# A change to a kernel

A Trainium2 kernel in raw Bass. Each change is traced through the code before it is run; then its result is given, and at the end why.

## The inputs

From the reference program:

~~~python
kernel_name = 'mk_gnn_preln_d1_gnn_r8_a29f98'
_drawn_inputs = setup_inputs
def setup_inputs(seed: int=0):
    np.random.seed(seed)
    _w = jnp.asarray
    def _rec_inputs():
        import jax
        import jax.numpy as jnp
        _gk = jax.random.key(seed)
        x = -8.776e-05 + 1 * jax.random.normal(jax.random.fold_in(_gk, 1), (6250, 256), jnp.float32)
        _s = jax.random.randint(jax.random.fold_in(_gk, 2), (100000,), 0, 6250, jnp.int32)
        _d = jax.random.randint(jax.random.fold_in(_gk, 3), (100000,), 0, 6250, jnp.int32)
        _loop = jnp.arange(6250, dtype=jnp.int32)
        src = jnp.concatenate([_s, _d, _loop])
        dst = jnp.concatenate([_d, _s, _loop])
        _o = jnp.argsort(dst, stable=True)
        src = src[_o]
        dst = dst[_o]
        edge_attr_128 = -0.000128692 + 0.999872 * jax.random.normal(jax.random.fold_in(_gk, 11), (206250, 128), jnp.float32)
        return (x, src, dst, edge_attr_128)
    x, src, dst, edge_attr_128 = _rec_inputs()
    def _L0_gnn_setup():
        import jax, jax.numpy as jnp
        import numpy as np
        N_NODES = 2500
        N_EDGES = 40000
        NODE_DIM = 256
        EDGE_DIM = 128
        key = jax.random.key(seed)
        ks = jax.random.split(key, 10)
        s_n = 1.0 / np.sqrt(NODE_DIM)
        s_e = 1.0 / np.sqrt(EDGE_DIM)
        return {'node_features': jax.random.normal(ks[0], (N_NODES, NODE_DIM), jnp.float32), 'edge_features': jax.random.normal(ks[1], (N_EDGES, EDGE_DIM), jnp.float32), 'edge_indices': jax.random.randint(ks[2], (N_EDGES, 2), 0, N_NODES, jnp.int64), 'W_node': jax.random.uniform(ks[3], (NODE_DIM, NODE_DIM), jnp.float32, -s_n, s_n), 'b_node': jax.random.uniform(ks[4], (NODE_DIM,), jnp.float32, -s_n, s_n), 'W_edge': jax.random.uniform(ks[5], (EDGE_DIM, NODE_DIM), jnp.float32, -s_e, s_e), 'b_edge': jax.random.uniform(ks[6], (NODE_DIM,), jnp.float32, -s_e, s_e), 'W_out': jax.random.uniform(ks[7], (NODE_DIM, NODE_DIM), jnp.float32, -s_n, s_n), 'b_out': jax.random.uniform(ks[8], (NODE_DIM,), jnp.float32, -s_n, s_n)}
    _L0_gnn_all = _L0_gnn_setup()
    _L0_gnn_in = {k: v for k, v in _L0_gnn_all.items() if k in ('W_node', 'b_node', 'W_edge', 'b_edge', 'W_out', 'b_out')}
    del _L0_gnn_all
    return {'x': x, 'src': src, 'dst': dst, 'edge_attr_128': edge_attr_128, 'L0_gnn_W_node': _L0_gnn_in['W_node'], 'L0_gnn_b_node': _L0_gnn_in['b_node'], 'L0_gnn_W_edge': _L0_gnn_in['W_edge'], 'L0_gnn_b_edge': _L0_gnn_in['b_edge'], 'L0_gnn_W_out': _L0_gnn_in['W_out'], 'L0_gnn_b_out': _L0_gnn_in['b_out']}
def setup_inputs(seed=0):
    import zlib
    import numpy as np
    out = dict(_drawn_inputs(seed))
    spreads = {}
    factors = {}
    for name, (base, spread) in spreads.items():
        noise = np.random.default_rng([zlib.crc32(name.encode()), seed]).standard_normal(out[name].shape)
        drawn = base * np.exp(spread * noise) if base else spread * noise
        out[name] = jnp.asarray(drawn.astype(out[name].dtype))
    for name, factor in factors.items():
        out[name] = (out[name] * factor).astype(out[name].dtype)
    return out
~~~

## The kernel

This version passes the check below. Parts that the changes do not touch are left out, as marked.

~~~python
import numpy as np
def gnn_program(nc, x, src, dst, edge_attr, w_node, b_node, w_edge, b_edge, w_out, b_out, out):
    import concourse.bass as bass
    from concourse import mybir
    from contextlib import ExitStack
    F32, BF16, I32 = mybir.dt.float32, mybir.dt.bfloat16, mybir.dt.int32
    ALU = mybir.AluOpType
    ACT = mybir.ActivationFunctionType
    AX = mybir.AxisListType
    P = 128
    N, D = x.shape
    E, K = edge_attr.shape
    H = D // P
    EPS = 1e-5
    TPG = 8
    GE = TPG * P
# ... lines 17 to 23 stand in the diff
    NPAIR = NT // 2
# ... lines 25 to 36 stand in the diff
        def sb(name, shape, dt=F32):
            return ctx.enter_context(nc.sbuf_tensor(name, shape, dt))
        def ps(name, shape, dt=F32):
            return ctx.enter_context(nc.psum_tensor(name, shape, dt))
        def sem(name):
            return ctx.enter_context(nc.semaphore(name))
        node_table = nc.dram_tensor("node_table", (N, D), F32, kind="Internal").ap()
        x_sb = sb("x_sb", [P, NQ * 4 * D])
        aggT = sb("aggT", [P, H, AW])
        gathered = sb("gathered", [P, 2, TPG, D])
        h_sb = gathered[:, :, 0:4, :]
# ... lines 48 to 62 stand in the diff
        ident = sb("ident", [P, P])
        iota_w = sb("iota_w", [P, BW])
        ones = sb("ones", [P, P])
# ... lines 66 to 73 stand in the diff
        mv = sb("mv", [P, 2, 4, 2])
        std = sb("std", [P, 2, 4])
        rstd = sb("rstd", [P, 2, 4])
        nmr = sb("nmr", [P, 2, 4])
        farmax = sb("farmax", [P, 1])
        farmax1 = sb("farmax1", [1, 1])
        far_flag = sb("far_flag", [1, 1], I32)
        redo_flag = sb("redo_flag", [1, 1], I32)
        s_idx = sb("s_idx", [P, 3], I32)
        s_f = sb("s_f", [P, 8])
        ps_T = [ps(f"ps_T{i}", [P, 4, P]) for i in range(2)]
        ps_E = [ps(f"ps_E{i}", [P, 2, D]) for i in range(2)]
        ps_A = [ps(f"ps_A{i}", [P, H, 256]) for i in range(2)]
        ps_B = [ps(f"ps_B{i}", [P, BW]) for i in range(2)]
        consts_set = sem("consts_set")
        ident_zero = sem("ident_zero")
        wn_loaded = sem("wn_loaded")
# ... lines 91 to 98 stand in the diff
        farmax_ready = sem("farmax_ready")
        flag_ready = sem("flag_ready")
# ... lines 101 to 113 left out
        idx_staged = sem("idx_staged")
        gather_turn = sem("gather_turn")
        vector_turn = sem("vector_turn")
        rows_landed = [[sem(f"rows_landed{s}{h}") for h in range(2)] for s in range(2)]
# ... lines 118 to 124 stand in the diff
        flushed = sem("flushed")
        g_go = sem("g_go")
# ... lines 127 to 153 left out
        FIRST = 0
        node_pairs_total = NPAIR + 1
        def xt(t, n=1):
            return x_sb[:, bass.ds(t * D, n * D)]
        def rows_of(ap, first, tiles):
            return ap[bass.ds(first * P, tiles * P), :].rearrange("(t p) d -> p t d", p=P)
# ... lines 160 to 183 stand in the diff
                sp.wait_ge(node_copied, v + 1)
                sp.dma_start(rows_of(node_table, 2 * v, 2), msg[:, u % 2, :, :]).then_inc(node_stored[u % 2], 16)
            for u in range(4):
                store_pair(0, u)
            with sp.Fori(1, NPAIR // 4) as i:
                for u in range(4):
                    store_pair(i, u)
            sp.wait_ge(node_copied, NPAIR + 1)
            sp.dma_start(node_table[N - NTAIL:N, :], msg[0:NTAIL, 0, 0, :]).then_inc(node_stored[0], 16)
# ... lines 193 to 204 stand in the diff
            sp.dma_start(e_sb[tp:tp + 1, 1, 0:tr * K], edge_attr[E - tr:E, :].rearrange("(p j) k -> p (j k)", p=1)
                         ).then_inc(e_loaded[1], 16)
# ... lines 207 to 226 stand in the diff
            sp.dma_start(out[N - NTAIL:N, :], msg[0:NTAIL, 0, 0, :]).then_inc(last_stored, 16)
            sp.wait_ge(last_stored, 32)
        @block.gpsimd
        def _(pool):
            def load_x(i, z):
# ... lines 232 to 260 stand in the diff
            def gather(i, s, tiles=TPG):
                pool.wait_ge(idx_staged, 2 * i + s + 1)
                pool.sem_inc(gather_turn, 1)
                for j in range(tiles):
                    pool.indirect_dma_start(out=gathered[:, s, j, :], out_offset=None, in_=node_table,
                                            in_offset=bass.IndirectOffsetOnAxis(ap=src_stage[:, s, j:j + 1], axis=0)
                                            ).then_inc(rows_landed[s][j // 4], 16)
            gather(0, 0)
            gather(0, 1)
            with pool.Fori(1, IT - 1) as i:
                gather(i, 0)
                gather(i, 1)
            gather(IT - 1, 0)
            gather(IT - 1, 1, TT)
            pool.wait_ge(flag_ready, 1)
            flag = pool.value_load(far_flag[0:1, 0:1], min_val=0, max_val=N)
            with pool.If(flag > 0):
                def gather_tile(tau):
                    pool.wait_ge(g_loaded, 64 * (tau + 1))
# ... lines 280 to 286 left out
        def _(act):
# ... lines 288 to 290 left out
            def normalise(i, z):
# ... lines 292 to 295 left out
                for t in range(4):
                    last = nc.scalar.activation(h_sb[:, z, t, :], xt(4 * w + t), ACT.Relu,
                                                bias=nmr[:, z, t:t + 1], scale=rstd[:, z, t:t + 1])
                last.then_inc(h_ready, 1)
            def copy_hT(i, u):
                v = 4 * i + u
                act.wait_ge(h_turned, v + 1)
                if not (isinstance(i, int) and i == FIRST and u < 2):
                    act.wait_ge(node_mm, v - 1)
                nc.scalar.copy(eT_sb[:, u % 2, :, :], ps_T[u % 2][:]).then_inc(hT_ready, 1)
            def node_iteration(i):
                for z in range(2):
                    nz, ni = (1, i) if z == 0 else (0, i + 1)
                    copy_hT(i, 2 * z)
# ... lines 310 to 316 stand in the diff
            with act.Fori(1, NPAIR // 4) as i:
                node_iteration(i)
            act.wait_ge(h_turned, NPAIR + 1)
            act.wait_ge(node_mm, NPAIR - 1)
            nc.scalar.copy(eT_sb[:, 0, 0:H, :], ps_T[0][:, 0:H, :]).then_inc(hT_ready, 1)
            def copy_eT(i, u):
                k = 4 * i + u
                act.wait_ge(e_turned, k + 1)
                if isinstance(i, int) and i == FIRST and u < 2:
# ... lines 326 to 328 left out
                nc.scalar.copy(eT_sb[:, u % 2, :, :], ps_T[u % 2][:]).then_inc(eT_ready, 1)
            def copies(lo, hi):
                with act.Fori(lo, hi) as i:
                    for u in range(4):
                        copy_eT(i, u)
            for u in range(4):
                copy_eT(0, u)
# ... lines 336 to 342 stand in the diff
                copies(b * 4 + 1, b * 4 + 4)
                act.wait_ge(out_ready, b)
                act.dma_start(rows_of(out, 2 * b - 4, 2), out_sb[:]).then_inc(out_stored, 16)
            for u in range(3):
                copy_eT(IT - 1, u)
            act.wait_ge(flag_ready, 1)
            flag = act.value_load(far_flag[0:1, 0:1], min_val=0, max_val=N)
            with act.If(flag > 0):
                with act.Fori(0, -(-E // P)) as tau:
                    act.wait_ge(g_eT, tau + 1)
                    nc.scalar.copy(eT_sb[:, 0, 0, :], ps_T[0][:, 0, :]).then_inc(g_eTc, 1)
            act.wait_ge(last_go, 1)
            redo = act.value_load(redo_flag[0:1, 0:1], min_val=0, max_val=N)
            with act.If(redo > 0):
                with act.Fori(0, EARLY) as v:
                    act.wait_ge(redo_go, v + 1)
                    nc.scalar.copy(aT_sb[:].rearrange("p h t n -> p h (t n)"),
                                   aggT[:, :, bass.ds(v * PER, PER)]).then_inc(redo_aT, 1)
# ... lines 361 to 363 left out
            nc.scalar.copy(aT_sb[:].rearrange("p h t n -> p h (t n)"),
                           aggT[:, :, EARLY * PER:(EARLY + 1) * PER]).then_inc(last_aT, 1)
# ... lines 366 to 371 stand in the diff
                if not (isinstance(i, int) and i == FIRST):
                    dve.wait_ge(std_done, w - 1)
                for t in range(4):
                    last = nc.vector.bn_stats(stat[:, z, t, :], xt(4 * w + t))
                last.then_inc(stats_done, 1)
                dve.wait_ge(stats_done, w + 1)
                dve.sem_inc(vector_turn, 1)
                for t in range(4):
                    last = nc.vector.bn_aggr(mv[:, z, t, :], stat[:, z, t, :])
                last.then_inc(moments_done, 1)
                dve.wait_ge(std_done, w + 1)
                if not (isinstance(i, int) and i == FIRST):
# ... lines 384 to 386 left out
                nc.vector.scalar_tensor_tensor(out=nmr[:, z, :], in0=mv[:, z, :, 0], scalar=-1.0, in1=rstd[:, z, :],
                                               op0=ALU.mult, op1=ALU.mult).then_inc(scale_ready, 1)
            def copy_nodes(i, u):
                v = 4 * i + u
                dve.wait_ge(node_mm, v + 1)
                if not (isinstance(i, int) and i == FIRST and u < 2):
                    dve.wait_ge(node_stored[u % 2], 16 * (2 * i + u // 2))
                nc.vector.tensor_tensor(msg[:, u % 2, :, :], ps_E[u % 2][:], bias2[:, 0, :, :], ALU.add
                                        ).then_inc(node_copied, 1)
            def node_iteration(i):
                for z in range(2):
                    nz, ni = (1, i) if z == 0 else (0, i + 1)
# ... lines 399 to 406 stand in the diff
                node_iteration(i)
# ... lines 408 to 489 stand in the diff
            def residual(summed, k, tile_sum, x_tiles, bias, result, ready):
                nc.vector.tensor_tensor(tile_sum, tile_sum, x_tiles, ALU.add).then_inc(summed, 1)
                dve.wait_ge(summed, k)
                nc.vector.tensor_tensor(result, tile_sum, bias, ALU.add).then_inc(ready, 1)
            def pair_residual(summed, k, v, ready):
                residual(summed, k, ps_B[0][:], xt(2 * v, 2), bias2[:, 2, :, :].rearrange("p t d -> p (t d)"),
                         out_sb[:].rearrange("p t d -> p (t d)"), ready)
            def block_of_iterations(b):
                edge_iterations(b * 4, b * 4 + 3)
                dve.wait_ge(out_mm, b)
                if not isinstance(b, int):
# ... lines 501 to 504 left out
            edge_iterations(1, 8)
            block_of_iterations(2)
# ... lines 507 to 526 stand in the diff
                        done[0] += 1
                        ins.then_inc(g_chain, 1)
                        dve.wait_ge(g_chain, CH * tau + done[0])
                    dve.wait_ge(g_loaded, 64 * (tau + 1))
                    link(nc.vector.tensor_copy(s_f[:, 0:2], s_idx[:, 1:3]))
                    link(nc.vector.tensor_tensor(s_f[:, 2:3], s_f[:, 0:1], s_f[:, 1:2], ALU.subtract))
                    link(nc.vector.tensor_scalar(s_f[:, 3:4], s_f[:, 2:3], 0.0, float(WIN - 1), ALU.max, ALU.min))
                    link(nc.vector.tensor_tensor(s_f[:, 3:4], s_f[:, 3:4], s_f[:, 2:3], ALU.not_equal))
                    link(nc.vector.tensor_scalar(s_f[:, 4:5], s_f[:, 0:1], 1.0, s_f[:, 3:4], ALU.add, ALU.mult))
# ... lines 536 to 547 stand in the diff
                        dve.wait_ge(g_sel, 2 * k + 2)
                        dve.wait_ge(g_sum, k + 1)
                        for h in range(H):
                            last = nc.vector.tensor_tensor(aggT[:, h, bass.ds(b * BW, BW)], aggT[:, h, bass.ds(b * BW, BW)],
                                                           ps_B[h][:], ALU.add)
                        last.then_inc(g_add, 1)
                        dve.wait_ge(g_add, k + 1)
                    link(nc.vector.memset(s_idx[:, 0:1], 0))
                    link(nc.vector.memset(s_idx[:, 1:2], -1))
                    nc.vector.sem_inc(g_go, 1)
                nc.vector.sem_inc(g_go, 1)
                with dve.Fori(0, -(-E // P)) as tau:
                    far_tile(tau)
# ... lines 561 to 576 left out
        def _(pe):
            def turn_h(i, u):
# ... lines 579 to 583 left out
                for t in range(2):
                    for h in range(H):
                        last = nc.tensor.transpose(ps_T[u % 2][:, 2 * t + h, :],
                                                   h_sb[:, u // 2, 2 * (u % 2) + t, h * P:(h + 1) * P], ident[:])
                last.then_inc(h_turned, 1)
            def node_product(i, u, tiles=2):
                v = 4 * i + u
                pe.wait_ge(hT_ready, v + 1)
                if not (isinstance(i, int) and i == FIRST and u < 2):
                    pe.wait_ge(node_copied, v - 1)
                for t in range(tiles):
                    for h in range(H):
                        last = nc.tensor.matmul(ps_E[u % 2][:, t, :], eT_sb[:, u % 2, 2 * t + h, :], wn_sb[:, h, :],
                                                start=(h == 0), stop=(h == H - 1))
                last.then_inc(node_mm, 1)
            def node_iteration(i):
                for z in range(2):
                    turn_h(i, 2 * z)
# ... lines 602 to 609 stand in the diff
            pe.wait_ge(h_ready, NQ)
            pe.wait_ge(hT_ready, NPAIR - 1)
            for h in range(H):
# ... lines 613 to 620 stand in the diff
                if u % 2 == 0:
                    if isinstance(i, int) and i == IT - 1 and s == 1:
                        pe.wait_ge(e_loaded[s], 16 * (i + 2))
                    else:
                        pe.wait_ge(e_loaded[s], 16 * (i + 1))
                if isinstance(i, int) and i == FIRST and u < 2:
                    pe.wait_ge(hT_ready, NPAIR + 1)
                else:
                    pe.wait_ge(eT_ready, k - 1)
                for t in range(4):
                    j = 4 * (u % 2) + t
                    last = nc.tensor.transpose(ps_T[u % 2][:, t, :], e_sb[:, s, j * K:(j + 1) * K], ident[:])
                last.then_inc(e_turned, 1)
            def edge_product(i, u, r):
                m = 8 * i + 2 * u + r
                if r == 0:
                    pe.wait_ge(eT_ready, 4 * i + u + 1)
                if isinstance(i, int) and i == FIRST and u == 0:
# ... lines 639 to 673 stand in the diff
            def out_product(sums, turned, tiles=2):
                for t in range(tiles):
                    for h in range(H):
                        last = nc.tensor.matmul(sums[:, t * D:(t + 1) * D], turned(h, t), wo_sb[:, h, :],
# ... lines 678 to 683 stand in the diff
            with pe.Fori(2, NBLK) as b:
                edge_iterations(b * 4, b * 4 + 2)
                pe.wait_ge(aT_ready, b - 1)
                pe.wait_ge(out_ready, b - 1)
# ... lines 688 to 694 stand in the diff
            pe.wait_ge(flag_ready, 1)
            flag = pe.value_load(far_flag[0:1, 0:1], min_val=0, max_val=N)
            with pe.If(flag > 0):
                with pe.Fori(0, -(-E // P)) as tau:
# ... lines 699 to 711 stand in the diff
            with pe.If(redo > 0):
                with pe.Fori(0, EARLY) as v:
                    pe.wait_ge(redo_aT, v + 1)
                    out_product(ps_B[0], lambda h, t: aT_sb[:, h, t, :]).then_inc(redo_mm, 1)
            pe.wait_ge(last_aT, 1)
            out_product(ps_B[0], lambda h, t: aT_sb[:, h, t, :]).then_inc(last_mm, 1)
            pe.wait_ge(last_aT, 2)
            out_product(ps_E[0].rearrange("p t d -> p (t d)"), lambda h, t: eT_sb[:, 0, h, :], tiles=1).then_inc(last_mm, 1)
_INS = ["x", "src", "dst", "edge_attr_128", "L0_gnn_W_node", "L0_gnn_b_node", "L0_gnn_W_edge", "L0_gnn_b_edge",
        "L0_gnn_W_out", "L0_gnn_b_out"]
def kernel(x, src, dst, edge_attr_128, L0_gnn_W_node, L0_gnn_b_node, L0_gnn_W_edge, L0_gnn_b_edge, L0_gnn_W_out,
# ... lines 723 to 734 left out
~~~

## The check

Each version is built for the chip and then run in the instruction-level simulator with its race detector on. The run must end, and the outputs must be finite and agree with the reference within bounds. A version can fail by a data race, a semaphore race, a deadlock, NaN or inf, wrong values, a read of memory that it has not written, or a refusal by the build. The simulator fills memory that was never written with NaN and refuses most reads of bytes that still belong to an earlier tile.

## Change 1, to the kernel above

~~~diff
--- before.py
+++ after.py
@@ -17,7 +17,10 @@
     G = -(-E // GE)
     GF = E // GE
     GTAIL = E - GF * GE
-    WIN = 64
+    QE = 4 * P
+    KQ = -(-E // QE)
+    WIN = 32
+    IE = 2 * GE
     NT = -(-N // P)
     NTAIL = N - (NT - 1) * P
     NQ = -(-NT // 4)
@@ -25,12 +28,13 @@
     BW = 512
     NB = -(-N // BW)
     AW = NB * BW
-    TT = -(-GTAIL // P)
+    TT = 4
     IT = G // 2
     NBLK = IT // 4
     PER = 2 * P
     EARLY = NBLK - 2
-    assert G % 2 == 0 and NT % 8 == 1 and AW >= N + WIN and 0 < TT <= 4
+    assert G % 2 == 0 and NT % 8 == 1 and AW >= N + WIN and 0 < GTAIL <= QE
+    assert AW >= 2 * IE and D == 2 * P
     assert IT == 4 * NBLK + 1 and NBLK >= 3 and EARLY == NPAIR - 1
     ctx = ExitStack()
     with ctx:
@@ -48,15 +52,17 @@
         e_sb = sb("e_sb", [P, 2, TPG * K])
         eT_sb = sb("eT_sb", [P, 2, 4, P])
         msg = sb("msg", [P, 4, 2, D])
-        sel = sb("sel", [P, 2, TPG, WIN])
-        src_all = sb("src_all", [P, G + 2, TPG], I32)
+        sel = sb("sel", [P, 2, 4, WIN])
+        far_sel = sb("far_sel", [P, BW])
+        idx_rows = aggT[:, 0, 0:2 * IE].rearrange("p (a e) -> p a e", a=2).bitcast(I32)
+        idx_nums = aggT[:, 1, 0:2 * IE].rearrange("p (a e) -> p a e", a=2)
+        src_all = sb("src_all", [P, 16, IT], I32)
         src_stage = sb("src_stage", [P, 2, TPG], I32)
-        dst_all = sb("dst_all", [P, G, TPG], I32)
-        dst_f = sb("dst_f", [P, G, TPG])
-        rel = sb("rel", [P, G, TPG])
-        far = dst_all[:, :, :].bitcast(F32)
-        base_f = sb("base_f", [P, G])
-        base_i = sb("base_i", [1, G], I32)
+        dst_f = sb("dst_f", [P, 16, IT])
+        rel = sb("rel", [P, 16, IT])
+        far = sb("far", [P, 16, IT])
+        base_f = sb("base_f", [P, 4, IT])
+        base_i = sb("base_i", [1, IT, 4], I32)
         wn_sb = sb("wn_sb", [P, H, D])
         we_sb = sb("we_sb", [P, D])
         wo_sb = sb("wo_sb", [P, H, D])
@@ -66,8 +72,13 @@
         bias2 = sb("bias2", [P, 3, 2, D])
         aT_sb = sb("aT_sb", [P, H, 2, P])
         out_sb = sb("out_sb", [P, 2, D])
-        settle_at = sb("settle_at", [1, 8 * (NBLK + 1)], I32)
-        early = sb("early", [1, 2, G])
+        settle_at = sb("settle_at", [1, 16 * (NBLK + 1)], I32)
+        early = sb("early", [1, 3, 4 * IT])
+        ones3 = sb("ones3", [3, P], BF16)
+        b_row = sb("b_row", [1, D])
+        b_part = sb("b_part", [1, 3, 2, D], BF16)
+        b_rest = sb("b_rest", [1, 2, D])
+        bias3 = sb("bias3", [3, 2, D], BF16)
         early_max = sb("early_max", [1, 2])
         eps_col = sb("eps_col", [P, 1])
         stat = sb("stat", [P, 2, 4, 6])
@@ -91,8 +102,7 @@
         weights_loaded = sem("weights_loaded")
         bias_loaded = sem("bias_loaded")
         idx_set = sem("idx_set")
-        src_loaded = sem("src_loaded")
-        dst_loaded = sem("dst_loaded")
+        src_ready = sem("src_ready")
         prep = sem("prep")
         base_ready = sem("base_ready")
         farT_ready = sem("farT_ready")
@@ -118,7 +128,11 @@
         e_turned = sem("e_turned")
         eT_ready = sem("eT_ready")
         edge_mm = sem("edge_mm")
-        edge_biased = sem("edge_biased")
+        bias_split = sem("bias_split")
+        bias3_loaded = sem("bias3_loaded")
+        idx_loaded = sem("idx_loaded")
+        nums_ready = sem("nums_ready")
+        idx_turned = sem("idx_turned")
         msg_ready = sem("msg_ready")
         sel_ready = sem("sel_ready")
         seg_done = sem("seg_done")
@@ -160,24 +174,26 @@
         block = ctx.enter_context(nc.Block())
         @block.sync
         def _(sp):
+            sp.dma_start(b_row[:], b_edge.rearrange("(a d) -> a d", a=1)).then_inc(bias_loaded, 16)
+            sp.wait_ge(idx_set, 2)
+            for a, arr in enumerate((src, dst)):
+                sp.dma_start(idx_rows[0:IT - 1, a, :], arr[0:(IT - 1) * IE].rearrange("(r e) -> r e", e=IE)
+                             ).then_inc(idx_loaded, 16)
+                sp.dma_start(idx_rows[IT - 1:IT, a, 0:E - (IT - 1) * IE],
+                             arr[(IT - 1) * IE:E].rearrange("(r e) -> r e", r=1)).then_inc(idx_loaded, 16)
             sp.dma_start(wn_sb[:], w_node.rearrange("(h p) d -> p h d", p=P)).then_inc(wn_loaded, 16)
-            for k, b in enumerate((b_node, b_edge, b_out)):
+            for k, b in ((0, b_node), (2, b_out)):
                 for t in range(2):
                     sp.dma_start(bias2[:, k, t, :], b.rearrange("(a d) -> a d", a=1).to_broadcast([P, D])
                                  ).then_inc(bias_loaded, 16)
             sp.dma_start(we_sb[:], w_edge).then_inc(weights_loaded, 16)
             sp.dma_start(wo_sb[:], w_out.rearrange("(h p) d -> p h d", p=P)).then_inc(weights_loaded, 16)
-            sp.wait_ge(idx_set, 2)
-            tp, tr = GTAIL // TT, GTAIL % TT
-            for arr, tile, landed in ((src, src_all, src_loaded), (dst, dst_all, dst_loaded)):
-                sp.dma_start(tile[:, 0:GF, :], arr[0:GF * GE].rearrange("(g p j) -> p g j", p=P, j=TPG)
-                             ).then_inc(landed, 16)
-                sp.dma_start(tile[0:tp, GF, 0:TT], arr[GF * GE:GF * GE + tp * TT].rearrange("(p j) -> p j", j=TT)
-                             ).then_inc(landed, 16)
-                sp.dma_start(tile[tp:tp + 1, GF, 0:tr], arr[E - tr:E].rearrange("(p j) -> p j", p=1)
-                             ).then_inc(landed, 16)
+            sp.wait_ge(bias_split, 8)
+            for k in range(3):
+                sp.dma_start(bias3[k:k + 1, :, :], b_part[0:1, k, :, :]).then_inc(bias3_loaded, 16)
             for s in range(2):
-                sp.dma_start(e_sb[:, s, :], edge_attr[s * GE:(s + 1) * GE, :].rearrange("(p j) k -> p (j k)", j=TPG)
+                sp.dma_start(e_sb[:, s, :].rearrange("p (c n) -> p c n", c=2),
+                             edge_attr[s * GE:(s + 1) * GE, :].rearrange("(c p j) k -> p c (j k)", c=2, j=4)
                              ).then_inc(e_loaded[s], 16)
             def store_pair(i, u):
                 v = 4 * i + u
@@ -193,12 +209,14 @@
             def load_edges(i, s):
                 g = 2 * i + s
                 sp.wait_ge(e_turned, 2 * g - 2)
-                sp.dma_start(e_sb[:, s, :], edge_attr[bass.ds(g * GE, GE), :].rearrange("(p j) k -> p (j k)", j=TPG)
+                sp.dma_start(e_sb[:, s, :].rearrange("p (c n) -> p c n", c=2),
+                             edge_attr[bass.ds(g * GE, GE), :].rearrange("(c p j) k -> p c (j k)", c=2, j=4)
                              ).then_inc(e_loaded[s], 16)
             with sp.Fori(1, G // 2 - 1) as i:
                 load_edges(i, 0)
                 load_edges(i, 1)
             load_edges(G // 2 - 1, 0)
+            tp, tr = GTAIL // TT, GTAIL % TT
             sp.wait_ge(e_turned, 2 * (G - 1) - 2)
             sp.dma_start(e_sb[0:tp, 1, 0:TT * K], edge_attr[GF * GE:GF * GE + tp * TT, :].rearrange("(p j) k -> p (j k)", j=TT)
                          ).then_inc(e_loaded[1], 16)
@@ -207,20 +225,20 @@
             sp.wait_ge(flag_ready, 1)
             flag = sp.value_load(far_flag[0:1, 0:1], min_val=0, max_val=N)
             with sp.If(flag > 0):
-                def load_tile(g, j, n):
-                    tau = g * TPG + j
-                    e0 = g * GE + j * P
+                def load_tile(k, j, n):
+                    tau = k * 4 + j
+                    e0 = k * QE + j * P
                     sp.wait_ge(g_go, tau + 1)
                     sp.dma_start(e_sb[0:n, 0, 0:K], edge_attr[bass.ds(e0, n), :]).then_inc(g_loaded, 16)
                     sp.dma_start(s_idx[0:n, 0:1], src[bass.ds(e0, n)].rearrange("(p a) -> p a", a=1)).then_inc(g_loaded, 16)
                     sp.dma_start(s_idx[0:n, 1:2], dst[bass.ds(e0, n)].rearrange("(p a) -> p a", a=1)).then_inc(g_loaded, 16)
-                    sp.dma_start(s_idx[:, 2:3], dst[bass.ds(g * GE, 1)].rearrange("(p a) -> p a", a=1)
+                    sp.dma_start(s_idx[:, 2:3], dst[bass.ds(k * QE, 1)].rearrange("(p a) -> p a", a=1)
                                  .to_broadcast([P, 1])).then_inc(g_loaded, 16)
-                with sp.Fori(0, GF) as g:
-                    with sp.Fori(0, TPG) as j:
-                        load_tile(g, j, P)
-                for j in range(-(-GTAIL // P)):
-                    load_tile(GF, j, min(P, GTAIL - j * P))
+                with sp.Fori(0, E // QE) as k:
+                    with sp.Fori(0, 4) as j:
+                        load_tile(k, j, P)
+                for j in range(-(-(E % QE) // P)):
+                    load_tile(E // QE, j, min(P, E % QE - j * P))
             sp.wait_ge(last_ready, 1)
             sp.dma_start(rows_of(out, 2 * EARLY, 2), out_sb[:]).then_inc(last_stored, 16)
             sp.wait_ge(last_ready, 2)
@@ -232,29 +250,31 @@
                 w = 2 * i + z
                 pool.dma_start(xt(4 * w, 4).rearrange("p (t d) -> p t d", d=D), rows_of(x, 4 * w, 4)
                                ).then_inc(x_loaded[z], 16)
+            pool.memset(idx_rows[:, 0, E - (IT - 1) * IE:IE], 0).then_inc(idx_set, 1)
+            pool.memset(idx_rows[:, 1, E - (IT - 1) * IE:IE], -1).then_inc(idx_set, 1)
             load_x(0, 0)
             load_x(0, 1)
+            pool.memset(ones3[:], 1.0).then_inc(consts_set, 1)
             pool.memset(ident[:], 0.0).then_inc(ident_zero, 1)
             pool.memset(ones[:], 1.0).then_inc(consts_set, 1)
             pool.memset(eps_col[:], EPS).then_inc(consts_set, 1)
             pool.wait_ge(ident_zero, 1)
             pool.affine_select(out=ident[:], in_=ident[:], compare_op=ALU.not_equal, fill=1.0, base=0,
                                pattern=[[-1, P]], channel_multiplier=1).then_inc(consts_set, 1)
-            pool.memset(src_all[:], 0).then_inc(idx_set, 1)
-            pool.memset(dst_all[:], -1).then_inc(idx_set, 1)
             pool.memset(x_sb[:, (NT - 1) * D:], 0.0).then_inc(consts_set, 1)
             pool.iota(iota_w[:], pattern=[[1, BW]], base=0, channel_multiplier=0,
                       allow_small_or_imprecise_dtypes=True).then_inc(consts_set, 1)
-            pool.iota(settle_at[:], pattern=[[PER, NBLK + 1], [0, 8]], base=-PER, channel_multiplier=0
+            pool.iota(settle_at[:], pattern=[[PER, NBLK + 1], [0, 16]], base=-PER, channel_multiplier=0
                       ).then_inc(consts_set, 1)
             with pool.Fori(1, NQ // 2) as i:
                 for z in range(2):
                     pool.wait_ge(x_loaded[z], 16 * i)
                     pool.sem_inc(gather_turn, 1)
                     load_x(i, z)
-            pool.wait_ge(consts_set, 6)
+            pool.wait_ge(consts_set, 7)
             pool.wait_ge(x_loaded[0], 16 * (NQ // 2))
             pool.dma_start(x_sb[0:NTAIL, (NT - 1) * D:NT * D], x[N - NTAIL:N, :]).then_inc(x_loaded[0], 16)
+            pool.wait_ge(idx_turned, 8)
             pool.memset(aggT[:], 0.0).then_inc(consts_set, 1)
             pool.wait_ge(node_stored[0], 16 * (NPAIR // 2 + 1))
             pool.wait_ge(node_stored[1], 16 * (NPAIR // 2))
@@ -310,7 +330,13 @@
                     deviation(ni, nz)
                     copy_hT(i, 2 * z + 1)
                     normalise(ni, nz)
-            act.wait_ge(consts_set, 6)
+            act.wait_ge(idx_loaded, 64)
+            nc.scalar.copy(idx_nums[0:IT, 0, :], idx_rows[0:IT, 0, :]).then_inc(nums_ready, 1)
+            act.wait_ge(idx_turned, 4)
+            for c, bank in enumerate((ps_T[0], ps_T[1], ps_A[0], ps_A[1])):
+                nc.scalar.copy(src_all[:, 4 * c:4 * c + 4, :], bank[:].rearrange("p a b -> p (a b)")[:, 0:4 * IT]
+                               .rearrange("p (t r) -> p t r", t=4)).then_inc(src_ready, 1)
+            act.wait_ge(consts_set, 7)
             deviation(0, 0)
             normalise(0, 0)
             node_iteration(0)
@@ -336,7 +362,7 @@
             copies(1, 8)
             with act.Fori(2, NBLK) as b:
                 copies(b * 4, b * 4 + 1)
-                act.wait_ge(flushed, 8 * b + 2)
+                act.wait_ge(flushed, 16 * b + 3)
                 act.wait_ge(out_mm, b - 1)
                 nc.scalar.copy(aT_sb[:].rearrange("p h t n -> p h (t n)"),
                                aggT[:, :, bass.ds(b * PER - 2 * PER, PER)]).then_inc(aT_ready, 1)
@@ -366,6 +392,26 @@
             nc.scalar.copy(eT_sb[:, 0, 0:H, :], aggT[:, :, NPAIR * PER:NPAIR * PER + P]).then_inc(last_aT, 1)
         @block.vector
         def _(dve):
+            split = [0]
+            def link_split(ins):
+                split[0] += 1
+                ins.then_inc(bias_split, 1)
+                dve.wait_ge(bias_split, split[0])
+            dve.wait_ge(bias_loaded, 80)
+            link_split(nc.vector.tensor_copy(b_part[0:1, 0, 0, :], b_row[:]))
+            link_split(nc.vector.tensor_tensor(b_rest[0:1, 0, :], b_row[:], b_part[0:1, 0, 0, :], ALU.subtract))
+            link_split(nc.vector.tensor_copy(b_part[0:1, 1, 0, :], b_rest[0:1, 0, :]))
+            link_split(nc.vector.tensor_tensor(b_rest[0:1, 1, :], b_rest[0:1, 0, :], b_part[0:1, 1, 0, :], ALU.subtract))
+            link_split(nc.vector.tensor_copy(b_part[0:1, 2, 0, :], b_rest[0:1, 1, :]))
+            for k in range(3):
+                nc.vector.tensor_copy(b_part[0:1, k, 1, :], b_part[0:1, k, 0, :]).then_inc(bias_split, 1)
+            dve.wait_ge(idx_loaded, 64)
+            nc.vector.tensor_copy(idx_nums[0:IT, 1, :], idx_rows[0:IT, 1, :]).then_inc(nums_ready, 1)
+            dve.wait_ge(idx_turned, 8)
+            for c, bank in enumerate((ps_E[0], ps_E[1], ps_B[0], ps_B[1])):
+                flat = bank[:] if c > 1 else bank[:].rearrange("p a b -> p (a b)")
+                nc.vector.tensor_copy(dst_f[:, 4 * c:4 * c + 4, :], flat[:, 0:4 * IT].rearrange("p (t r) -> p t r", t=4)
+                                      ).then_inc(prep, 1)
             def statistics(i, z):
                 w = 2 * i + z
                 dve.wait_ge(x_loaded[z], 16 * (i + 1))
@@ -399,8 +445,7 @@
                     statistics(ni, nz)
                     copy_nodes(i, 2 * z)
                     copy_nodes(i, 2 * z + 1)
-            dve.wait_ge(consts_set, 6)
-            dve.wait_ge(bias_loaded, 96)
+            dve.wait_ge(consts_set, 7)
             statistics(0, 0)
             node_iteration(0)
             with dve.Fori(1, NPAIR // 4) as i:
@@ -408,82 +453,76 @@
             dve.wait_ge(node_mm, NPAIR + 1)
             dve.wait_ge(node_stored[0], 16 * (NPAIR // 2))
             nc.vector.tensor_tensor(msg[:, 0, 0, :], ps_E[0][:, 0, :], bias2[:, 0, 0, :], ALU.add).then_inc(node_copied, 1)
-            dve.wait_ge(src_loaded, 48)
+            dve.wait_ge(src_ready, 4)
             for s in range(2):
-                nc.vector.tensor_copy(src_stage[:, s, :], src_all[:, s, :]).then_inc(idx_staged, 1)
-            dve.wait_ge(dst_loaded, 48)
-            nc.vector.tensor_copy(dst_f[:], dst_all[:]).then_inc(prep, 1)
+                nc.vector.tensor_copy(src_stage[:, s, :], src_all[:, 8 * s:8 * s + 8, 0]).then_inc(idx_staged, 1)
             dve.wait_ge(base_ready, 1)
-            nc.vector.tensor_copy(base_f[:], ps_B[0][:, 0:G]).then_inc(prep, 1)
-            dve.wait_ge(prep, 2)
-            nc.vector.tensor_tensor(rel[:], dst_f[:], base_f[:].unsqueeze(2).to_broadcast([P, G, TPG]), ALU.subtract
-                                    ).then_inc(prep, 1)
-            def one_hot(i, s):
-                g = 2 * i + s
-                if not (isinstance(i, int) and i == FIRST):
-                    dve.wait_ge(seg_done, 4 * g - 4)
-                nc.vector.tensor_tensor(sel[:, s, :, :],
-                                        iota_w[:, 0:WIN].unsqueeze(1).to_broadcast([P, TPG, WIN]),
-                                        rel[:, bass.ds(g, 1), :].rearrange("p a j -> p (a j)").unsqueeze(2)
-                                        .to_broadcast([P, TPG, WIN]),
+            nc.vector.tensor_copy(base_f[:], ps_B[0][:, 0:4 * IT].rearrange("p (c r) -> p c r", c=4)).then_inc(prep, 1)
+            dve.wait_ge(prep, 5)
+            for c in range(4):
+                nc.vector.tensor_tensor(rel[:, 4 * c:4 * c + 4, :], dst_f[:, 4 * c:4 * c + 4, :],
+                                        base_f[:, c, :].unsqueeze(1).to_broadcast([P, 4, IT]), ALU.subtract
+                                        ).then_inc(prep, 1)
+            nc.vector.tensor_copy(base_i[:], base_f[0:1, :, :].rearrange("a c r -> a r c")).then_inc(prep, 1)
+            dve.wait_ge(prep, 10)
+            def one_hot(i, u):
+                k = 4 * i + u
+                if not (isinstance(i, int) and i == FIRST and u < 2):
+                    dve.wait_ge(seg_done, 2 * k - 2)
+                nc.vector.tensor_tensor(sel[:, u % 2, :, :],
+                                        iota_w[:, 0:WIN].unsqueeze(1).to_broadcast([P, 4, WIN]),
+                                        rel[:, 4 * u:4 * u + 4, bass.ds(i, 1)].to_broadcast([P, 4, WIN]),
                                         ALU.is_equal).then_inc(sel_ready, 1)
-            def multiply(i, s, q):
-                m = 8 * i + 4 * s + q
+            def multiply(i, u, r):
+                m = 8 * i + 2 * u + r
+                s, h, q = u // 2, u % 2, 2 * (u % 2) + r
+                if r == 0:
+                    dve.wait_ge(rows_landed[s][h], 64 * (i + 1))
                 dve.wait_ge(edge_mm, m + 1)
-                nc.vector.tensor_tensor(ps_E[q % 2][:], ps_E[q % 2][:], bias2[:, 1, :, :], ALU.add).then_inc(edge_biased, 1)
-                if q % 2 == 0:
-                    dve.wait_ge(rows_landed[s][q // 2], 64 * (i + 1))
-                dve.wait_ge(edge_biased, m + 1)
                 if not (isinstance(i, int) and i == FIRST and s == 0):
                     dve.wait_ge(seg_done, m - 3)
-                nc.vector.tensor_tensor(msg[:, q, :, :], ps_E[q % 2][:], gathered[:, s, 2 * q:2 * q + 2, :], ALU.mult
+                nc.vector.tensor_tensor(msg[:, q, :, :], ps_E[r][:], gathered[:, s, 2 * q:2 * q + 2, :], ALU.mult
                                         ).then_inc(msg_ready, 1)
-            def flush(g, slot, pairs=None):
-                base = dve.value_load(base_i[0:1, bass.ds(g, 1)], min_val=0, max_val=N - 1)
-                dve.wait_ge(seg_done, 4 * g + 4 if pairs is None else pairs)
-                dve.wait_ge(flushed, g + 1)
+            def flush(i, u):
+                k = 4 * i + u
+                base = dve.value_load(base_i[0:1, bass.ds(i, 1), u], min_val=0, max_val=N - 1)
+                dve.wait_ge(seg_done, 2 * k + 2)
+                dve.wait_ge(flushed, k + 1)
                 nc.vector.tensor_tensor(aggT[:, :, bass.ds(base, WIN)], aggT[:, :, bass.ds(base, WIN)],
-                                        ps_A[slot][:, :, 0:WIN], ALU.add).then_inc(flushed, 1)
+                                        ps_A[u % 2][:, :, 0:WIN], ALU.add).then_inc(flushed, 1)
             def stage_indices(i, s):
                 nc.vector.tensor_copy(src_stage[:, s, :],
-                                      src_all[:, bass.ds(2 * i + s + 2, 1), :].rearrange("p a j -> p (a j)")
+                                      src_all[:, 8 * s:8 * s + 8, bass.ds(i + 1, 1)].rearrange("p j a -> p (j a)")
                                       ).then_inc(idx_staged, 1)
             def edge_iteration(i):
-                first = isinstance(i, int) and i == FIRST
                 last = isinstance(i, int) and i == IT - 1
-                for s in range(2):
-                    one_hot(i, s)
-                    multiply(i, s, 0)
-                    if not (first and s == 0):
-                        flush(2 * i + s - 1, 1 - s)
-                    multiply(i, s, 1)
-                    if last and s == 1:
-                        break
-                    multiply(i, s, 2)
-                    multiply(i, s, 3)
-                    if not last:
-                        dve.wait_ge(msg_ready, 8 * i + 4 * s + 4)
-                        stage_indices(i, s)
-            nc.vector.tensor_copy(base_i[0:1, :], dst_f[0:1, :, 0]).then_inc(prep, 1)
-            dve.wait_ge(prep, 4)
-            dve.wait_ge(consts_set, 7)
+                for u in range(3 if last else 4):
+                    one_hot(i, u)
+                    multiply(i, u, 0)
+                    multiply(i, u, 1)
+                    if u % 2 == 1 and not last:
+                        dve.wait_ge(msg_ready, 8 * i + 2 * u + 2)
+                        stage_indices(i, u // 2)
+                    if not (isinstance(i, int) and i == FIRST and u == 0):
+                        flush(*((i, u - 1) if u else (i - 1, 3)))
+            dve.wait_ge(consts_set, 8)
             nc.vector.sem_inc(flushed, 1)
             edge_iteration(0)
-            dve.wait_ge(prep, 4)
-            nc.vector.tensor_scalar(far, rel[:], 0.0, float(WIN - 1), ALU.max, ALU.min).then_inc(prep, 1)
-            dve.wait_ge(prep, 5)
-            nc.vector.tensor_tensor(far, far, rel[:], ALU.not_equal).then_inc(prep, 1)
-            dve.wait_ge(prep, 6)
-            nc.vector.scalar_tensor_tensor(out=far, in0=dst_f[:], scalar=1.0, in1=far, op0=ALU.add, op1=ALU.mult
+            nc.vector.tensor_scalar(far[:], rel[:], 0.0, float(WIN - 1), ALU.max, ALU.min).then_inc(prep, 1)
+            dve.wait_ge(prep, 11)
+            nc.vector.tensor_tensor(far[:], far[:], rel[:], ALU.not_equal).then_inc(prep, 1)
+            dve.wait_ge(prep, 12)
+            nc.vector.scalar_tensor_tensor(out=far[:], in0=dst_f[:], scalar=1.0, in1=far[:], op0=ALU.add, op1=ALU.mult
                                            ).then_inc(prep, 1)
-            dve.wait_ge(prep, 7)
-            nc.vector.tensor_reduce(farmax[:], far.rearrange("p g j -> p (g j)"), AX.X, ALU.max).then_inc(farmax_ready, 1)
-            nc.vector.tensor_copy(early[0:1, 0, 0:G - 1], settle_at[0:1, 0:G - 1]).then_inc(prep, 1)
-            dve.wait_ge(prep, 8)
-            nc.vector.tensor_tensor(early[0:1, 1, 0:G - 1], early[0:1, 0, 0:G - 1], base_f[0:1, 1:G], ALU.is_gt
+            dve.wait_ge(prep, 13)
+            nc.vector.tensor_reduce(farmax[:], far[:].rearrange("p g j -> p (g j)"), AX.X, ALU.max).then_inc(farmax_ready, 1)
+            nc.vector.tensor_copy(early[0:1, 0, 0:KQ - 2], settle_at[0:1, 0:KQ - 2]).then_inc(prep, 1)
+            nc.vector.tensor_copy(early[0:1, 1, :], base_i[0:1, :, :].rearrange("a r c -> a (r c)")).then_inc(prep, 1)
+            dve.wait_ge(prep, 15)
+            nc.vector.tensor_tensor(early[0:1, 2, 0:KQ - 2], early[0:1, 0, 0:KQ - 2], early[0:1, 1, 2:KQ], ALU.is_gt
                                     ).then_inc(prep, 1)
-            dve.wait_ge(prep, 9)
-            nc.vector.tensor_reduce(early_max[0:1, 0:1], early[0:1, 1, 0:G - 1], AX.X, ALU.max).then_inc(prep, 1)
+            dve.wait_ge(prep, 16)
+            nc.vector.tensor_reduce(early_max[0:1, 0:1], early[0:1, 2, 0:KQ - 2], AX.X, ALU.max).then_inc(prep, 1)
             def edge_iterations(lo, hi):
                 with dve.Fori(lo, hi) as i:
                     edge_iteration(i)
@@ -507,20 +546,20 @@
             with dve.Fori(3, NBLK) as b:
                 block_of_iterations(b)
             edge_iteration(IT - 1)
-            flush(G - 1, 1, pairs=4 * (G - 1) + 2)
-            dve.wait_ge(flushed, G + 1)
+            flush(IT - 1, 2)
+            dve.wait_ge(flushed, KQ + 1)
             dve.wait_ge(farT_ready, 1)
             nc.vector.tensor_reduce(farmax1[:], ps_B[1][0:1, 0:P], AX.X, ALU.max).then_inc(prep, 1)
-            dve.wait_ge(prep, 11)
+            dve.wait_ge(prep, 18)
             nc.vector.tensor_tensor(early_max[0:1, 1:2], early_max[0:1, 0:1], farmax1[:], ALU.max).then_inc(prep, 1)
-            dve.wait_ge(prep, 12)
+            dve.wait_ge(prep, 19)
             nc.vector.tensor_copy(redo_flag[:], early_max[0:1, 1:2]).then_inc(prep, 1)
-            dve.wait_ge(prep, 13)
+            dve.wait_ge(prep, 20)
             nc.vector.tensor_copy(far_flag[:], farmax1[:]).then_inc(flag_ready, 1)
             dve.wait_ge(flag_ready, 1)
             flag = dve.value_load(far_flag[0:1, 0:1], min_val=0, max_val=N)
             with dve.If(flag > 0):
-                CH = 10
+                CH = 9
                 def far_tile(tau):
                     done = [0]
                     def link(ins):
@@ -536,12 +575,11 @@
                     link(nc.vector.tensor_scalar(s_f[:, 5:6], s_f[:, 4:5], -1.0, None, ALU.add))
                     dve.wait_ge(g_mm, tau + 1)
                     dve.wait_ge(g_rows, 16 * (tau + 1))
-                    link(nc.vector.tensor_tensor(ps_E[0][:, 0, :], ps_E[0][:, 0, :], bias2[:, 1, 0, :], ALU.add))
                     link(nc.vector.tensor_tensor(msg[:, 0, 0, :], ps_E[0][:, 0, :], gathered[:, 0, 0, :], ALU.mult))
                     dve.sem_inc(vector_turn, 1)
                     with dve.Fori(0, NB) as b:
                         k = tau * NB + b
-                        nc.vector.tensor_scalar(sel[:, 0, :, :].rearrange("p j w -> p (j w)"), iota_w[:],
+                        nc.vector.tensor_scalar(far_sel[:], iota_w[:],
                                                 s_f[:, 5:6], None, ALU.is_equal).then_inc(g_sel, 1)
                         dve.wait_ge(g_sel, 2 * k + 1)
                         nc.vector.tensor_scalar(s_f[:, 5:6], s_f[:, 5:6], -float(BW), None, ALU.add).then_inc(g_sel, 1)
@@ -602,8 +640,18 @@
                     turn_h(i, 2 * z + 1)
                     node_product(i, 2 * z)
                     node_product(i, 2 * z + 1)
-            pe.wait_ge(consts_set, 6)
+            pe.wait_ge(consts_set, 7)
+            pe.wait_ge(nums_ready, 2)
+            for a, banks in enumerate(((ps_T[0], ps_T[1], ps_A[0], ps_A[1]), (ps_E[0], ps_E[1], ps_B[0], ps_B[1]))):
+                for c, bank in enumerate(banks):
+                    flat = bank[:] if a == 1 and c > 1 else bank[:].rearrange("p a b -> p (a b)")
+                    by_tile = idx_nums[0:IT, a, c * QE:(c + 1) * QE].rearrange("r (p t) -> r t p", t=4)
+                    for t in range(4):
+                        last = nc.tensor.transpose(flat[:, t * IT:(t + 1) * IT], by_tile[:, t, :], ident[0:IT, 0:IT])
+                    last.then_inc(idx_turned, 1)
             pe.wait_ge(wn_loaded, 16)
+            pe.wait_ge(src_ready, 4)
+            pe.wait_ge(prep, 4)
             node_iteration(0)
             with pe.Fori(1, NPAIR // 4) as i:
                 node_iteration(i)
@@ -613,8 +661,8 @@
                 last = nc.tensor.transpose(ps_T[0][:, h, :], h_sb[:, 0, 0, h * P:(h + 1) * P], ident[:])
             last.then_inc(h_turned, 1)
             node_product(NPAIR // 4, 0, tiles=1)
-            pe.wait_ge(prep, 1)
-            nc.tensor.matmul(ps_B[0][:, 0:G], ones[0:1, :], dst_f[0:1, :, 0], start=True, stop=True).then_inc(base_ready, 1)
+            nc.tensor.matmul(ps_B[0][:, 0:4 * IT], ones[0:1, :], dst_f[0:1, 0:16:4, :], start=True, stop=True
+                             ).then_inc(base_ready, 1)
             def turn_edges(i, u):
                 k = 4 * i + u
                 s = u // 2
@@ -639,35 +687,36 @@
                     pe.wait_ge(node_copied, NPAIR + 1)
                 else:
                     pe.wait_ge(msg_ready, m - 1)
+                nc.tensor.matmul(ps_E[r][:], ones3[:], bias3[:], start=True, stop=False, skip_group_check=True)
                 for t in range(2):
                     last = nc.tensor.matmul(ps_E[r][:, t, :], eT_sb[:, u % 2, 2 * r + t, :], we_sb[:],
-                                            start=True, stop=True)
+                                            start=False, stop=True, skip_group_check=True)
                 last.then_inc(edge_mm, 1)
             def sum_pair(i, u, r):
-                m = 8 * i + 2 * u + r
-                s, q = u // 2, 2 * (u % 2) + r
-                g = 2 * i + s
-                if q == 0:
-                    pe.wait_ge(sel_ready, g + 1)
-                    if not (isinstance(i, int) and i == FIRST):
-                        pe.wait_ge(flushed, g)
+                k, m = 4 * i + u, 8 * i + 2 * u + r
+                if r == 0:
+                    pe.wait_ge(sel_ready, k + 1)
+                    if not (isinstance(i, int) and i == FIRST and u < 2):
+                        pe.wait_ge(flushed, k)
                 pe.wait_ge(msg_ready, m + 1)
                 for t in range(2):
                     for h in range(H):
-                        last = nc.tensor.matmul(ps_A[s][:, h, 0:WIN], msg[:, q, t, h * P:(h + 1) * P],
-                                                sel[:, s, 2 * q + t, :],
-                                                start=(q == 0 and t == 0 and h == 0),
-                                                stop=(q == 3 and t == 1), skip_group_check=True)
+                        last = nc.tensor.matmul(ps_A[u % 2][:, h, 0:WIN],
+                                                msg[:, 2 * (u % 2) + r, t, h * P:(h + 1) * P],
+                                                sel[:, u % 2, 2 * r + t, :],
+                                                start=(r == 0 and t == 0 and h == 0),
+                                                stop=(r == 1 and t == 1), skip_group_check=True)
                 last.then_inc(seg_done, 1)
             def edge_iteration(i):
-                for u in range(3 if isinstance(i, int) and i == IT - 1 else 4):
-                    turn_edges(i, u)
-                    pi, pu = (i, u - 1) if u else (i - 1, 3)
+                last = isinstance(i, int) and i == IT - 1
+                for u in range(3 if last else 4):
+                    edge_product(i, u, 0)
                     if not (isinstance(i, int) and i == FIRST and u == 0):
-                        sum_pair(pi, pu, 0)
-                        sum_pair(pi, pu, 1)
-                    edge_product(i, u, 0)
+                        sum_pair(*((i, u - 1) if u else (i - 1, 3)), 1)
+                    if not (last and u == 2):
+                        turn_edges(*((i, u + 1) if u < 3 else (i + 1, 0)))
                     edge_product(i, u, 1)
+                    sum_pair(i, u, 0)
             def edge_iterations(lo, hi):
                 with pe.Fori(lo, hi) as i:
                     edge_iteration(i)
@@ -678,6 +727,8 @@
                                                 start=(h == 0), stop=(h == H - 1))
                 return last
             pe.wait_ge(weights_loaded, 32)
+            pe.wait_ge(bias3_loaded, 48)
+            turn_edges(0, 0)
             edge_iteration(0)
             nc.tensor.sem_inc(out_mm, 1)
             edge_iterations(1, 8)
@@ -688,7 +739,6 @@
                 out_product(ps_B[0], lambda h, t: aT_sb[:, h, t, :]).then_inc(out_mm, 1)
                 edge_iterations(b * 4 + 2, b * 4 + 4)
             edge_iteration(IT - 1)
-            sum_pair(IT - 1, 2, 0)
             sum_pair(IT - 1, 2, 1)
             pe.wait_ge(farmax_ready, 1)
             nc.tensor.transpose(ps_B[1][0:1, 0:P], farmax[:], ident[:]).then_inc(farT_ready, 1)
@@ -699,13 +749,14 @@
                     pe.wait_ge(g_loaded, 64 * (tau + 1))
                     nc.tensor.transpose(ps_T[0][:, 0, :], e_sb[:, 0, 0:K], ident[:]).then_inc(g_eT, 1)
                     pe.wait_ge(g_eTc, tau + 1)
-                    nc.tensor.matmul(ps_E[0][:, 0, :], eT_sb[:, 0, 0, :], we_sb[:], start=True, stop=True
+                    nc.tensor.matmul(ps_E[0][:, 0, :], ones3[:], bias3[:, 0, :], start=True, stop=False)
+                    nc.tensor.matmul(ps_E[0][:, 0, :], eT_sb[:, 0, 0, :], we_sb[:], start=False, stop=True
                                      ).then_inc(g_mm, 1)
                     with pe.Fori(0, NB) as b:
                         pe.wait_ge(g_sel, 2 * (tau * NB + b) + 1)
                         for h in range(H):
                             last = nc.tensor.matmul(ps_B[h][:], msg[:, 0, 0, h * P:(h + 1) * P],
-                                                    sel[:, 0, :, :].rearrange("p j w -> p (j w)"), start=True, stop=True)
+                                                    far_sel[:], start=True, stop=True)
                         last.then_inc(g_sum, 1)
             pe.wait_ge(last_go, 1)
             redo = pe.value_load(redo_flag[0:1, 0:1], min_val=0, max_val=N)
~~~

### Trace

**Step 1. Hunks in order.**
- Constants: QE=512, KQ=403, WIN 64→32, IE=2048, TT=4. Asserts reworded.
- SBUF: `sel` halves its tiles, `far_sel` is new, `idx_rows`/`idx_nums` alias `aggT`, index tables become `[P,16,IT]`, and `ones3`, `b_row`, `b_part`, `b_rest`, `bias3` are new.
- Semaphores: `src_ready`, `bias_split`, `bias3_loaded`, `idx_loaded`, `nums_ready`, `idx_turned` arrive; `src_loaded`, `dst_loaded`, `edge_biased` go.
- SP: row index loads, bias parts, edge loads as `(c p j)`, far loads by 512.
- Pool: tail memsets, `ones3`, `consts_set` 7/8, `aggT` clear behind `idx_turned` 8.
- ACT: index casts, `src_all` evacuation, `flushed` at `16 * b + 3`.
- DVE: bias split, `dst_f`, per-chunk `one_hot`/`multiply`/`flush`, `prep` renumbered, CH 10→9.
- PE: index transposes, base product, bias by matmul, reordered `edge_iteration`, far path.

**Step 2. Constants and space.** N=6250, E=206250, G=202, GTAIL=426, IT=101, NBLK=25, EARLY=23, AW=6656. Asserts: 426≤512, 6656≥4096, 101=4·25+1, 23=24−1. All hold. SBUF bytes per partition: x_sb and aggT 106496, gathered 16384, e_sb 8192, eT_sb 4096, msg 8192, sel 1024, far_sel 2048, four index tables 25856, src_stage 64, base_f and base_i 3232, weights 5120, ident/iota/ones 3072, bias2 6144, aT and out 4096, settle_at 1664, early 4848, bias pieces 256+1024+3072+2048+1024=7424, small tiles 424. The sum is 208376. The Trainium skill's SBUF page gives 224 KiB less 16 KiB, which is 212992 bytes. It fits, with room for small padding.

**Step 3. Index rows: is every byte read written first?** Row 100 holds 206250−204800=1450 entries. Pool memsets columns 1450..2047 on all partitions (src 0, dst −1), `idx_set` reaches 2, and SP waits for 2. The DMAs fill rows 0..99 fully and row 100 up to 1450. Four DMAs give `idx_loaded` 64, the full total, so no partial count can meet it. ACT and DVE cast `[0:IT]` only. Rows 101..127 are never read.

**Step 4. Transposes.** PE waits `consts_set` 7 (ones3, ones, eps, affine, x tail, iota_w, settle_at: seven) and `nums_ready` 2. Each output is `[128,101]` at `t*IT`, and 4·101=404≤512 columns. Input is `[101,128]` with identity `[101,101]`. Bank column t·101+r at partition p is `arr[2048r+512c+4p+t]`. No output accumulates, so clearing bits is harmless. ACT reads ps_T/ps_A after `idx_turned` 4 while PE writes ps_E/ps_B: eight 2 KiB tensors, different banks. DVE waits 8. PE then waits `src_ready` 4 and `prep` 4 before `node_iteration(0)`, so no bank is reused early.

**Step 5. Does `aggT` clear too soon, or lock up?** The memset waits `idx_turned` 8; PE reached that after `nums_ready` 2, hence after both casts and the DMAs. The chain orders every alias access. Start-up waits: Pool memsets → SP → DVE `bias_loaded` 80 (five DMAs) → casts → PE. Pool's path to `consts_set` 7 depends on none of these. No cycle. DVE waits `consts_set` 8 before any flush, and Pool waits for 7 before producing the eighth.

**Step 6. Bias split.** Five linked steps and three copies make 8; SP waits 8. Each dependent DVE step waits `bias_split`, as the same-engine warning in the Trainium skill's VectorE page demands. `bias3` (three partitions) is awaited at 48. `ps_E[r][:]` is 512 columns with `start=True`, clearing that bank; two fp32 matmuls with `start=False` add on top. Three bf16 parts carry 24 bits. The operands of each matmul share a dtype.

**Step 7. Base, rel, prep.** `dst_f[0:1, 0:16:4, :]` supplies 4·101 values to 404 columns; element counts agree, though out is 2-D and the moving operand 3-D. The Trainium skill does not say how the builder compares those. prep: dst_f 4, base_f 5, rel 6–9, base_i 10, far 11–13, early copies 14–15, is_gt 16, reduce 17, farmax1 18, early_max 19, redo 20. Every wait matches. Padding chunk 403 has base −1, but no flush loads it.

**Step 8. Layout agreement.** Edge load: chunk c, partition p, tile j is edge 1024g+512c+4p+j. `src_all[:, 8s+j', i]` is chunk 2s+j'//4, tile j'%4. `gathered[:, s, 2q..]` with q=2(u%2)+r gives index 4u+2r+t, equal to the `sel` and `eT_sb` tile. Tail: 106 rows of 4 plus 2, the same order; padded dst −1 matches no iota value. `stage_indices` merges j (stride 101) with a size-one axis; a unit axis needs no address change.

**Step 9. PE/DVE loop, chunk k.** PE: product(k,0), sum(k−1,1), turn(k+1), product(k,1), sum(k,0).
- k=0: turn(0,0) is issued ahead; product(0,0) waits `eT_ready` 1 and `node_copied` 25. sum(0,0) waits `sel_ready` 1, `msg_ready` 1; DVE supplies both from `edge_mm` 1.
- Middle k: product(k,0) needs `msg_ready` 2k−1, sum(k−1,1) 2k, sum(k,0) `flushed` k, meaning chunk k−2 flushed. DVE one_hot(k) needs `seg_done` 2k−2; multiply needs `edge_mm` 2k+1, 2k+2; flush(k−1) needs `seg_done` 2k, issued before turn(k+1). No cycle.
- Slots: sel and ps_A by k%2, msg by m%4 with `seg_done` m−3: exactly the last reader each time.
- Last: i=100 runs u=0..2, then sum(402,1) gives 806=2·402+2; flush(402) makes `flushed` 404=KQ+1.
turn(100,2) is called with integer i and waits 16·102, covering both tail DMAs. Lines 326–328, the eT_sb reuse wait in `copy_eT`, are left out.

**Step 10. ACT's new wait.** At block b ACT has copied k≤16b+3 and waits for `flushed` 16b+3, that is chunk 16b+1. That flush sits in step 16b+2, whose turn(16b+3) needs `eT_ready` 16b+2: met. No deadlock. Data: chunks from 16b+2 must start at 256(b−1) or later. At about 33 edges per node, b=2 gives 527 against 256, b=24 gives about 5989 against 5888. `settle_at[k−2]` tests the same limit.

**Step 11. Window and staging.** 512 edges span about 16 nodes, under 32. `src_stage` slot s is rewritten after both halves' rows and `msg_ready` 8i+2u+2, so the earlier gather has read it and `gathered` is free. First writes to `msg` follow `rows_landed`, which follows Pool's `node_stored` waits.

**Step 12. Far path.** Tiles 402·4+4=1612=⌈E/128⌉. Links: 7 plus 2 memsets = 9 = CH. `far_sel` is written by DVE before `g_sel`.

**Step 13. Weighing.** No count, slot or layout disagrees. Riskiest new access is the use of `aggT` as index staging, closed by `pool.wait_ge(idx_turned, 8)`. The remaining doubt is builder acceptance of the 2-D/3-D base matmul and the unit-axis merge, and unseen lines. The forecast is a pass.

Verdict before the run: it passes the check (chance of passing: 83 in 100).

### Result

The version passed the check.

## Why change 1 passed

A near version failed with a data race:

~~~text
RaceCondition: Serialization hazard (Pool instruction with Q7 core 0 writing SBUF partitions 96-111 then Pool instruction with Q7 core 6 writing SBUF partitions 96-111): the earlier instruction is Pool instruction #6 and engine Pool is only synchronized with Pool instructions through #4 when the current instruction issues; two Q7 cores both reading, or both writing, the same 16 SBUF partitions at the same time can corrupt data and hang the Pool engine (seen on trn2 hardware). Make the Pool engine wait for the earlier instruction's completion before it issues the current one.
Earlier instruction:
[cut]
~~~

From that version to this one:

~~~diff
--- before.py
+++ after.py
@@ -251,6 +251,6 @@
                 pool.dma_start(xt(4 * w, 4).rearrange("p (t d) -> p t d", d=D), rows_of(x, 4 * w, 4)
                                ).then_inc(x_loaded[z], 16)
-            pool.memset(idx_rows[96:P, 0, E - (IT - 1) * IE:IE], 0).then_inc(idx_set, 1)
-            pool.memset(idx_rows[96:P, 1, E - (IT - 1) * IE:IE], -1).then_inc(idx_set, 1)
+            pool.memset(idx_rows[:, 0, E - (IT - 1) * IE:IE], 0).then_inc(idx_set, 1)
+            pool.memset(idx_rows[:, 1, E - (IT - 1) * IE:IE], -1).then_inc(idx_set, 1)
             load_x(0, 0)
             load_x(0, 1)
~~~

The riskiest place is the opening of the Pool queue. The two index memsets are followed by other Pool memsets with no wait between them.

The near version wrote `idx_rows[96:P, ...]`. Pool counts its Q7 cores from the operand's start partition, so core 0 served partitions 96-111. A Pool instruction starting at partition 0 serves those partitions with core 6. The message names this pair, core 0 then core 6, both writing 96-111. It adds that Pool was synchronized only through #4 while the earlier instruction was #6. Its code lines are cut here: the earlier one is one of the two index memsets, and the later one is likely a following full-height memset such as `pool.memset(ident[:], 0.0)`.

The passing version writes `idx_rows[:, ...]`. Every printed Pool compute operand (`ident`, `ones`, `eps_col`, `x_sb`, `iota_w`, `aggT`, and the short `ones3`, `settle_at`) then starts at partition 0, so one core always serves the same 16 partitions.

The deciding rule comes from the message. The Trainium skill's GPSIMD page supports it: consecutive Pool instructions are not a barrier between cores. The memset still lands before the row loads through `sp.wait_ge(idx_set, 2)`.

The trace in hindsight. The forecast was right. Step 3 noted "Pool memsets columns 1450..2047 on all partitions" but used it only for written bytes. No step asked which Q7 core serves which partitions, so the near version's risk was not closed. Steps 4, 5, 7 and 9 decided the rest; their recounted semaphore values hold.

Step 8 is loose at "gives index 4u+2r+t": that is the row among an iteration's 16 tiles, as in `src_all`; inside slot s the `gathered` index is 4(u%2)+2r+t, and the `sel` and `eT_sb` tile is 2r+t. The pairing is still right.

Step 9 rested on left-out lines 326–328. Step 7's doubt about the base matmul's shape and step 8's unit-axis merge are settled for the build and simulator; a chip run is not run.

To carry over. When a change adds Pool compute instructions or narrows their partition range, compare start partitions with the neighbouring unwaited Pool instructions: different starts can put two Q7 cores on the same 16 partitions.
